# A change to a kernel

A Trainium2 kernel in raw Bass. Each change is traced through the code before it is run; then its result is given, and at the end why.

## The inputs

The reference program's inputs, by name, type and shape:

~~~text
x: float32 [8, 112, 256]
ctx_1024: float32 [8, 375, 256]
mask_1xSxS2_ik0: int32 [1, 112, 375]
mask_BxSxS2_ik1: int32 [8, 112, 375]
g_xattn: float32 [4]
g_ffn: float32 [4]
L0_xattn_qkv_w: float32 [768, 256]
L0_xattn_qkv_b: float32 [768]
L0_xattn_sa_out_w: float32 [256, 256]
L0_xattn_sa_out_b: float32 [256]
L0_xattn_in_proj_w: float32 [768, 256]
L0_xattn_in_proj_b: float32 [768]
L0_xattn_mha_out_w: float32 [256, 256]
L0_xattn_mha_out_b: float32 [256]
L0_xattn_lin1_w: float32 [1024, 256]
L0_xattn_lin1_b: float32 [1024]
L0_xattn_lin2_w: float32 [256, 1024]
L0_xattn_lin2_b: float32 [256]
L0_xattn_ln1_g: float32 [256]
L0_xattn_ln1_b: float32 [256]
L0_xattn_ln2_g: float32 [256]
L0_xattn_ln2_b: float32 [256]
L0_xattn_ln3_g: float32 [256]
L0_xattn_ln3_b: float32 [256]
L0_ffn_W_r: float32 [256, 256]
L0_ffn_W_k: float32 [256, 256]
L0_ffn_W_v: float32 [256, 256]
L0_ffn_mu_r: float32 [256]
L0_ffn_mu_k: float32 [256]
L1_xattn_Wq: float32 [256, 128]
L1_xattn_bq: float32 [128]
L1_xattn_Wk: float32 [256, 128]
L1_xattn_bk: float32 [128]
L1_xattn_Wv: float32 [256, 128]
L1_xattn_bv: float32 [128]
L1_xattn_Wo: float32 [128, 256]
L1_xattn_bo: float32 [256]
L1_ffn_gate_w: float32 [16, 256]
L1_ffn_Wg: float32 [16, 512, 256]
L1_ffn_Wu: float32 [16, 512, 256]
L1_ffn_Wd: float32 [16, 256, 512]
L1_ffn_Ws_g: float32 [512, 256]
L1_ffn_Ws_u: float32 [512, 256]
L1_ffn_Ws_d: float32 [256, 512]
L2_xattn_Wq: float32 [256, 256]
L2_xattn_bq: float32 [256]
L2_xattn_Wk: float32 [256, 256]
L2_xattn_bk: float32 [256]
L2_xattn_Wv: float32 [256, 256]
L2_xattn_bv: float32 [256]
L2_xattn_Wo: float32 [256, 256]
L2_xattn_bo: float32 [256]
L2_ffn_ln1_w: float32 [2, 256]
L2_ffn_ln1_b: float32 [2, 256]
L2_ffn_ln2_w: float32 [2, 256]
L2_ffn_ln2_b: float32 [2, 256]
L2_ffn_wq: float32 [2, 256, 256]
L2_ffn_wk: float32 [2, 256, 256]
L2_ffn_wv: float32 [2, 256, 256]
L2_ffn_wo: float32 [2, 256, 256]
L2_ffn_bq: float32 [2, 256]
L2_ffn_bk: float32 [2, 256]
L2_ffn_bv: float32 [2, 256]
L2_ffn_bo: float32 [2, 256]
L2_ffn_gate_w: float32 [2, 256, 8]
L2_ffn_gate_b: float32 [2, 8]
L2_ffn_e_w1: float32 [2, 8, 256, 1024]
L2_ffn_e_b1: float32 [2, 8, 1024]
L2_ffn_e_w2: float32 [2, 8, 1024, 256]
L2_ffn_e_b2: float32 [2, 8, 256]
L3_xattn_w_q: float32 [256, 1024]
L3_xattn_w_k: float32 [256, 1024]
L3_xattn_w_v: float32 [256, 1024]
L3_xattn_w_o: float32 [1024, 256]
L3_ffn_w_gate: float32 [1024, 256]
L3_ffn_w_up: float32 [1024, 256]
L3_ffn_w_down: float32 [256, 1024]
~~~

## The kernel

This version passes the check below. Parts that the changes do not touch are left out, as marked.

~~~python
from contextlib import ExitStack
import numpy as np
import concourse.bass as bass
from concourse import mybir
F32 = mybir.dt.float32
BF16 = mybir.dt.bfloat16
I32 = mybir.dt.int32
U32 = mybir.dt.uint32
ALU = mybir.AluOpType
ACT = mybir.ActivationFunctionType
AX_X = mybir.AxisListType.X
B, T, C = 8, 112, 256
S2 = 375
P = 128
# ... lines 15 to 27 left out
MAX_OF = -(-B * T // P)
TOK_SLOTS = 4
MAX_CHUNKS = (B * T * TOP2 + E2 * (P - 1)) // P
MIN_TURNS = -(-B * T * TOP2 // (P * TOK_SLOTS))
MAX_TURNS = -(-MAX_CHUNKS // TOK_SLOTS)
# ... lines 33 to 35 left out
ROWS = ["sa_b", "ln1_g", "ln1_b", "l0_bv", "l0_bo", "ln2_g", "ln2_b", "lin2_b", "ln3_g", "ln3_b",
# ... lines 37 to 44 left out
    def at(self, it, r=0, j=0):
# ... lines 46 to 60 left out
class Attention:
    def __init__(self, tiles, heads, d, keys, key_tiles, wq, wk, wv, bq=None, bk=None, bv=None,
# ... lines 63 to 70 left out
        self.steps = heads // self.group
        self.stay = 2 if self.paired and not self.whole_pairs else 1
        self.wq, self.wk, self.wv, self.bq, self.bk, self.bv = wq, wk, wv, bq, bk, bv
        self.mask, self.guard, self.scale = mask, guard, float(d) ** -0.5
# ... lines 75 to 77 left out
    def rows(self, s, j):
# ... lines 79 to 85 left out
def flamingo(nc, A, out):
    ctx = ExitStack()
    with ctx:
# ... lines 89 to 106 left out
        rows = sb("rows", [P, len(ROWS), C])
# ... lines 108 to 133 left out
        ids = sb("seq_experts", [T, B, TOP2], I32)
        b1q = sb("moe_b1", [P, SEQ_SLOTS, FF // P])
        tok_slot = sb("token_slots", [T, PAIRS], U32)
        tok_ids = sb("chunk_experts", [1, MAX_TURNS * TOK_SLOTS + 1], I32)
        tok_base = sb("chunk_rows", [1, MAX_TURNS * TOK_SLOTS + 4], I32)
# ... lines 139 to 147 left out
        LB = 4864
        arena = sb("arena", [P, LANES * LB])
# ... lines 150 to 184 left out
        off = {}
        for j in range(LANES):
# ... lines 187 to 190 left out
            off["n"] = at["n"] - 256 - j * LB
            E_odd.append(arena[:, j * LB + off["n"] + T:j * LB + off["n"] + T + S2])
            y.append(cut(arena, 256)[0:T, :])
            xT.append(three(cut(arena, 2 * T), 2))
            off["q"] = at["n"] - j * LB
# ... lines 196 to 198 left out
            off["e"] = at["n"] - j * LB
            E.append(cut(arena, 4 * T))
            off["p"] = at["n"] - j * LB
            PT.append(cut(arena, 4 * T))
            ga.append(arena[0:T, j * LB + off["e"]:j * LB + off["e"] + 512])
            off["s"] = at["n"] - j * LB
            spread.append(cut(arena, P)[0:T, :])
            at["n"] += at["n"] % 2
            off["c"] = at["n"] - j * LB
            cT.append(three(cut(arena, 2 * S2), 2))
            off["w"] = at["n"] - j * LB
            wide.append(cut(arena, 1024))
            accs.append(three(arena[0:T, j * LB + off["w"] + 256:j * LB + off["w"] + 256 + 2 * C], 2))
            assert at["n"] <= (j + 1) * LB, at["n"] - j * LB
        assert 2 * 2 * 4 * T <= off["e"] * 1
# ... lines 214 to 216 left out
        PT_all = lanes[:, :, off["p"]:off["p"] + 4 * T]
        PT_odd = [lanes[:, :, off["w"] + 2 * T:off["w"] + 5 * T],
                  stream[:, 24 * P:24 * P + LANES * 3 * T].rearrange("p (j w) -> p j w", j=LANES)]
        inv_all, OT_all = lanes[:, :, off["n"]:off["n"] + T], lanes[:, :, off["w"]:off["w"] + 8 * T]
# ... lines 221 to 234 left out
        n += LANES * FF
        x_rows = [[stream[0:T, n + j * 2 * C:n + j * 2 * C + C] for j in range(LANES)], xn]
        x_steps = [[stream[0:T, n + j * 2 * C + C:n + (j + 1) * 2 * C] for j in range(LANES)], y]
        assert n + LANES * 2 * C <= 8192
        assert off["w"] + 1024 + 20 * LANES <= LB
        tinies = [tiny, three(arena[0:T, off["w"] + 1024:off["w"] + 1024 + 20 * LANES], 20)]
        gate_bank, up_bank = [bank[0], bank[5], bank[2]], [bank[1], bank[6], bank[3]]
        x_turn_bank, turn_banks = [bank_bf[3], bank_bf[4]], [[bank_bf[4], bank_bf[4]], [bank_bf[4], bank_bf[3]]]
        down_banks = [[bank[7], bank[7]], [bank[7], bank[6]]]
        proj3_bank = [bank[7], bank[0], bank[2], bank[3]]
        gate_rows = [[arena[0:E2, j * LB + at_:j * LB + at_ + T] for j in range(LANES)]
                     for at_ in (off["s"], off["c"] + 520)]
        gate_rows_all = [lanes[0:E2, :, at_:at_ + T] for at_ in (off["s"], off["c"] + 520)]
        acc_pairs = [[lanes[0:T, 2 * h:2 * h + 2, off["w"] + 256 + it * C:off["w"] + 256 + (it + 1) * C]
                      for h in range(2)] for it in range(ITERS)]
        h2w = [three(arena[:, j * LB + off["c"]:j * LB + off["c"] + 2 * KC * T], 2) for j in range(LANES)]
        n = off["c"] + 72
        hrow = [three(arena[0:T, j * LB + n:j * LB + n + 2 * C], 2) for j in range(LANES)]
        n += 2 * C
        picks = arena[0:T, n:n + P].rearrange("t (g e) -> t g e", e=E2)
        picks_of = arena[0:T, n:n + P].rearrange("t (b k e) -> t b k e", k=TOP2, e=E2)
        before = arena[0:T, LB + n:LB + n + T]
        steps = arena[0:1, LB + n + T:LB + n + T + 30]
        groups_before = arena[:, 2 * LB + n:2 * LB + n + P]
        n += 3 * LB
        chunks_before = arena[0:E2, n:n + P]
        chunks_upto, whole = arena[0:E2, n + P:n + P + E2], arena[0:E2, n + P + E2:n + P + E2 + MAX_OF]
        of_expert = arena[:, n + P + 15:n + P + 15 + E2]
        assert n + P + 15 + E2 <= 3 * LB + off["w"]
        count = arena[:, 2048:2048 + T]
        place = arena[0:T, LB + 2048:LB + 2048 + P].rearrange("t (g e) -> t g e", e=E2)
        placef = arena[0:T, 2 * LB + 2048:2 * LB + 2048 + PAIRS]
# ... lines 267 to 272 stand in the diff
        SPARE = E2 * MAX_OF
        tok_hid = [arena[:, s * LB + 2048:s * LB + 2048 + 8 * P] for s in range(2)]
        tok_x = [arena[:, (2 + s) * LB + 2048:(2 + s) * LB + 2048 + C] for s in range(2)]
        tok_xT = [three(arena[:, (2 + s) * LB + 2048 + C:(2 + s) * LB + 2048 + 2 * C], 2) for s in range(2)]
        tok_y = [arena[:, (2 + s % 2) * LB + 2048 + (2 + s // 2) * C:(2 + s % 2) * LB + 2048 + (3 + s // 2) * C]
                 for s in range(TOK_SLOTS)]
        tok_got = stream[0:T, 4096:8192].rearrange("t (i j k c) -> t i j k c", i=ITERS, j=LANES, k=TOP2)
        def col(name, i=0, n=1):
            at_ = 0
            for k, v in COLS.items():
                if k == name:
                    return cols[:, at_ + i:at_ + i + n]
                at_ += v
        def row(name, n=T):
            return rows[0:n, ROWS.index(name), :]
        def row2(l, name, n=T):
            return rows[0:n, l * len(ROWS2) + ROWS2.index(name), :]
        NORM_A, NORM_B, NORM_A2, NORM_B2 = range(4)
        def f_norms(l):
            return (0, 2, 4, 5) if l == 0 else (0, 1, 2, 3)
        def norm_counts(n, of_x=1):
            m = n - of_x
            return dict(stats_done=m, var_ready=m, veps_ready=2 * m, rstd_ready=2 * m, normed=n)
        def attn_counts(a):
            m, g = a.tiles, a.tiles * a.steps
            return dict(kq_out=m, v_out=m, k_ready=0 if a.whole_pairs else m, q_ready=m, v_ready=m, scores=g,
                        v_split=m if a.paired else 0, rowmin_ready=g, probs=g, probs_turned=g, probs_T=g, probs_rest_T=g, probs_used=g,
                        rinv_ready=m * (2 if a.guard else 1), rinv_spread=m, rinv_out=m, rinv_T=m, o_T=m)
        def twice(r, j):
            return E_odd[j] if r % 2 else E[j]
        def turned_wide(r):
            return PT_odd[0] if r % 2 else PT_all
# ... lines 305 to 308 left out
        def no_mask(j):
            return zero_col[0:T, :].broadcast_to([T, S2])
# ... lines 311 to 347 left out
        p_m.append(phase(MAX_TURNS, lanes=1, tok_turned=TOK_SLOTS, tok_xT=TOK_SLOTS, tok_h_out=2 * TOK_SLOTS,
                         tok_gelu=2 * TOK_SLOTS, tok_y_out=TOK_SLOTS, tok_y_kept=TOK_SLOTS))
# ... lines 350 to 372 left out
        s_tw = [make(f"token_moe_weights_loaded{s}") for s in range(TOK_SLOTS)]
        s_xr = [make(f"token_rows_loaded{s}") for s in range(2)]
        s_yst = [make(f"token_outputs_stored{s}") for s in range(2)]
        s_route, s_rmm, s_tokadd, s_scat, s_zero, s_rconst, s_tid, s_picks, s_wo0 = (make(n) for n in (
# ... lines 377 to 392 left out
        def x_means(v, u, group):
# ... lines 394 to 396 left out
            turn_of = bass.ds(group * LANES, LANES)
# ... lines 398 to 400 left out
        def x_rstds(g, u, group):
            turn_of = bass.ds(group * LANES, LANES)
            wait_first(g, s_xveps, u + 1)
            g.tensor_tensor(x_rstd[:, turn_of], x_veps[:, turn_of], minus_half[0:T, :], ALU.pow).then_inc(s_xrstd, 1)
        def x_norm(v, k, p, it, dst):
            wait_first(v, s_xrstd, it + (use[k] + 1))
            for j in range(LANES):
                b = it * LANES + j
                v.tensor_scalar(dst(j), x_at(it, j), x_mean[:, bass.ds(b, 1)], x_rstd[:, bass.ds(b, 1)],
# ... lines 410 to 412 left out
        def norm_stats(v, p, it, r, src, ready=None):
# ... lines 414 to 437 left out
        def turn(pe, p, it, r, rn, src, idle=0, free=None):
# ... lines 439 to 494 left out
        def attend_tensor(pe, a, p, it, rx, keys_of, keys_ready, onto=None, free=None, ahead=0, last_step=None):
            def keys_queries(m, j):
# ... lines 497 to 503 left out
                else:
                    pe.wait_ge(*p["rowmin_ready"].at(it, m * a.steps - 1, j))
# ... lines 506 to 520 left out
            def scores_of(r):
                m, s = r // a.steps, r % a.steps
                for j in range(LANES):
                    rows = a.rows(s, j)
# ... lines 525 to 530 left out
                    if a.whole_pairs:
                        lhs, rhs = qT[j][rows, 0, :], split[j][rows, :, :]
                    else:
                        lhs = split[j][rows, a.odd(s, 0), :] if a.paired else qT[j][rows, 0, :]
                        rhs = kT[j][rows, 0:a.keys]
                    pe.matmul(bank_s[j][0:T, 0:a.group * a.keys], lhs, rhs, start=True, stop=True)\
                        .then_inc(p["scores"].sem, 1)
            def turn_probs(r):
                m, s = r // a.steps, r % a.steps
# ... lines 540 to 553 left out
            def outputs_of(r):
                m, s = r // a.steps, r % a.steps
# ... lines 556 to 562 left out
                for first in range(0, LANES, a.strips):
                    for i in range(n):
                        for j in range(first, min(first + a.strips, LANES)):
                            t, rows = 0 if a.whole_pairs else i, a.rows(s, j)
                            if a.paired:
                                e, f = a.odd(s, i), t * P + rows.start
                                v = a.by_parity[j][0:a.key_w, e, f:f + a.strip]
                            else:
                                v = V[j][0:a.key_w, t, rows]
                            last = pe.matmul(outs[rows, j * T:(j + 1) * T], v, a.turned(r)[0:a.key_w, j, i * T:(i + 1) * T],
# ... lines 573 to 586 left out
            for m in range(a.tiles):
                for s in range(a.steps):
                    r = m * a.steps + s
                    if s >= 2:
                        outputs_of(r - 2)
                    if s + 1 < a.steps:
# ... lines 593 to 627 left out
        def attend_vector(v, a, p, it, between=None, ahead=0, last_step=None):
# ... lines 629 to 647 left out
            def keep_v(m, j):
# ... lines 649 to 653 left out
                else:
                    bv = a.bv[0:a.key_w, m * P:(m + 1) * P].unsqueeze(1).broadcast_to([a.key_w, a.key_tiles, P])
# ... lines 656 to 668 left out
            def keep_rest(r):
# ... lines 670 to 672 left out
                if a.whole_pairs:
                    if r % a.steps + 1 < a.steps and (between is None or r not in between):
# ... lines 675 to 681 left out
            def invert_sums(m):
                v.wait_ge(*p["probs"].at(it, (m + 1) * a.steps - 1, LANES - 1))
# ... lines 684 to 689 left out
            def scale_heads(m):
                v.wait_ge(*p["probs_used"].at(it, (m + 1) * a.steps - 1))
# ... lines 692 to 700 left out
            for m in range(a.tiles):
                for s in range(a.steps):
                    r = m * a.steps + s
                    if s:
                        keep_rest(r - 1)
                    if s + 1 < a.steps:
# ... lines 707 to 728 left out
        def attend_scalar(act, a, p, it, ahead=0, own=()):
# ... lines 730 to 739 left out
            def exps(r, j):
                act.wait_ge(*p["rowmin_ready"].at(it, r, j))
                for i in range(a.group):
                    ks, h, n = slice(i * a.keys, (i + 1) * a.keys), a.head(r % a.steps, j, i), r % 2 * 2 + i
# ... lines 744 to 747 left out
            def keep_probs(r):
                if a.whole_pairs and r % a.steps + 1 < a.steps and r not in own:
# ... lines 750 to 765 left out
            for m in range(a.tiles):
                for s in range(a.steps):
                    r = m * a.steps + s
# ... lines 769 to 785 left out
        def attend_gpsimd(g, a, p, it, between=None):
            for m in range(a.tiles):
                if a.paired:
                    for j in range(LANES):
                        g.wait_ge(*p["v_ready"].at(it, m, j))
                        n = a.key_tiles
                        g.tensor_tensor(a.by_parity[j][0:a.key_w, :, 0:n * P].rearrange("s e (k f) -> s e k f", k=n),
                                        V[j][0:a.key_w, 0:n, :].unsqueeze(1).broadcast_to([a.key_w, 2, n, P]),
                                        parity_row[0:a.key_w, :, :].unsqueeze(2).broadcast_to([a.key_w, 2, n, P]),
# ... lines 795 to 798 left out
                for j in range(LANES):
                    last = g.tensor_copy(three(spread[j], a.heads),
                                         rinv[:, j, 0:a.heads].unsqueeze(2).broadcast_to([T, a.heads, a.d]))
# ... lines 802 to 809 left out
        def project_out(pe, p, it, r, w, ready, onto=False, stop=True, lanes_of=range(LANES), to=bank_s):
# ... lines 811 to 813 left out
                for c in range(n):
                    last = pe.matmul(to[j][0:T, 0:C], OT[j][:, c, :], w[:, c, :], start=(c == 0 and not onto),
                                     stop=(stop and c == n - 1))
                last.then_inc(p["proj_out"].sem, 1)
        def x_at(it, j):
            return X[:, it * LANES + j, :]
        def add_gated(v, p, it, src, gate, ready):
            for j in range(LANES):
                v.wait_ge(*ready(j))
                v.scalar_tensor_tensor(x_at(it, j), src(j), gates[0:T, gate:gate + 1], x_at(it, j), ALU.mult,
                                       ALU.add).then_inc(p["x_added"].sem, 1)
        at["n"] = 0
        xnT_all = cut(arena, KC * B * T).rearrange("p (k b t) -> p k b t", k=KC, b=B)
        hbuf = [arena[:, at["n"] + h * 4 * T:at["n"] + (h + 1) * 4 * T] for h in range(2)]
        assert at["n"] + 8 * T <= off["c"]
        xn_all = cut(arena, B * C)[0:T, :].rearrange("t (b c) -> t b c", b=B)
        sel = cut(arena, CAP * P)[0:T, :].rearrange("t (c g) -> t c g", c=CAP)
        selw = cut(arena, CAP * P)[0:T, :].rearrange("t (g c) -> t g c", c=CAP)
        n = off["c"] + 2 * S2
        expert_rows = arena[0:T, n:n + 2 * B * C].rearrange("s (b h f) -> s b h f", b=B, h=2)
        at["n"] = n + 2 * B * C
        assert at["n"] <= LB + off["c"]
        taken = cut(arena, KC * E1 * B * CAP).rearrange("p (k e n) -> p k e n", k=KC, e=E1)
        eo = cut(arena, E1 * C)[0:T, :].rearrange("s (e c) -> s e c", e=E1)
        selT = cut(arena, B * 2 * T)[0:T, :].rearrange("s (b h t) -> s b h t", b=B, h=2)
        assert at["n"] <= 3 * LB + off["c"]
        score = cut(arena, B * E1)[0:T, :].rearrange("t (b e) -> t b e", b=B)
        scoreT, scoreT2 = cut(arena, T), cut(arena, T)
        top16, topi16, topf = cut(arena, 16), cut(arena, 16, U32), cut(arena, CAP)
        rsc = cut(arena, 4 * LANES)[0:T, :].rearrange("t (n j) -> t n j", n=4)
        assert at["n"] <= LANES * LB, at["n"]
# ... lines 845 to 852 stand in the diff
                    three(region[:, n + 2048:n + 3072], 4))
        def moe_slot(s):
            if s < 2:
                return (three(stream[:, s * 4096:s * 4096 + 2048], 2),
                        three(stream[:, s * 4096 + 2048:s * 4096 + 4096], 8))
            n = (s - 2) * 2 * LB
            return three(arena[:, n:n + 2048], 2), three(arena[:, n + LB:n + LB + 2048], 8)
        def seq_hid(s):
            return arena[:, s * LB + 2048:s * LB + 2048 + 8 * T]
        ctx_turn = {"l0": 0, "l1": 1, "l2": 2, "l3": 3}
        def ctx_ready(which):
            return lambda it, j: (s_ctx[j], it * 16 + (ctx_turn[which] * ITERS * 16 + 16))
        end = {k: (v.sem, v.base + n) for k, (v, n) in {
            "l0x": (p_l0x["x_added"], B), "l0f": (p_l0f["x_added"], B), "l1x": (p_l1x["x_added"], B),
            "sh": (p_sh["added"], B), "l2x": (p_l2x["x_added"], B), "l3x": (p_l3x["x_added"], B),
            "l3f": (p_l3f["x_added"], B), "f0": (p_f[0]["acc_ready"], B), "f1": (p_f[1]["acc_ready"], B),
            "m1": (p_m[1]["added"], ITERS * SEQ_ITEMS)}.items()}
        block = ctx.enter_context(nc.Block())
        @block.sync
        def _(sp):
            def load(dst, src, s):
                sp.dma_start(dst, src).then_inc(s, 16)
            def weight(dst, name, s):
                load(dst, A[name].rearrange("(k p) n -> p k n", p=P), s)
            def context(which, it, j, before=None):
                if before is not None:
                    sp.wait_ge(*before)
                load(cT[j], A["ctxT"][:, it * LANES + j, :].rearrange("(k p) s -> p k s", p=P), s_ctx[j])
            load(X[:, 0:LANES, :], A["x"][0:LANES].rearrange("b t c -> t b c"), s_x)
            load(ident[:, :], A["identity"], s_x)
            load(cols[:, :], A["columns"], s_x)
            load(gates[:, :], A["gates"].partition_broadcast(P), s_x)
            for dst, name in ((w_sv, "l0_wsv"), (w_so, "l0_wso")):
                weight(dst, name, s_wl0)
            load(rows[:, 0:7, :], A["rows"][0:7].partition_broadcast(P), s_wl0)
            load(X[:, LANES:, :], A["x"][LANES:].rearrange("b t c -> t b c"), s_raw3)
            for dst, name in ((w_q0, "l0_wq"), (w_k0, "l0_wk"), (w_v0, "l0_wv")):
                weight(dst, name, s_wl3)
            for j in range(LANES):
                context("l0", 0, j)
            load(rows[:, 7:, :], A["rows"][7:].partition_broadcast(P), s_const)
            load(causal[:, :], A["causal"], s_const)
            load(iota[:, :], A["iota"], s_const)
            load(iota8[:, :], A["iota8"].partition_broadcast(T), s_const)
            load(gate_b[:, :, :], A["moe_gate_b"].partition_broadcast(T), s_const)
            for dst, name in ((w_o0, "l0_wo"), (w_l1, "l0_w1"), (w_l2, "l0_w2"), (w_r, "l0_wr"),
                              (w_k, "l0_wkk"), (w_v, "l0_wvv"), (w_q1, "l1_wq"), (w_k1, "l1_wk"),
                              (w_v1, "l1_wv"), (w_o1, "l1_wo")):
                weight(dst, name, s_wo0)
            for dst, name in ((w_sg, "ws_g"), (w_su, "ws_u"), (w_sd, "ws_d"), (w_gate1, "l1_gate"),
                              (w_q2, "l2_wq"), (w_k2, "l2_wk"), (w_v2, "l2_wv"), (w_o2, "l2_wo"),
# ... lines 904 to 911 stand in the diff
                load(wg, A["e_wg"][e].rearrange("(k p) n -> p k n", p=P), s_ew[s])
                load(wu, A["e_wu"][e].rearrange("(k p) n -> p k n", p=P), s_ew[s])
                load(wd, A["e_wd"][e].rearrange("(k p) n -> p k n", p=P), s_ew[s])
            for s in range(2):
                expert(s, s)
            for j in range(LANES):
                context("l0", 1, j, p_l0x["v_out"].at(0, a0.tiles - 1, j))
            sp.wait_ge(*end["l0x"])
            load(maskb[0].bitcast(I32), A["mask1"][0], s_const)
            for j in range(LANES):
                context("l1", 0, j, p_l0x["v_out"].at(1, a0.tiles - 1, j))
            for j in range(LANES):
                context("l1", 1, j, p_l1x["v_out"].at(0, a1.tiles - 1, j))
            sp.wait_ge(*end["l1x"])
            load(rows[:, 0:2 * len(ROWS2), :], A["rows2"].partition_broadcast(P), s_rows2)
            for e in range(2, EX_SLOTS):
                expert(e, e)
            def rows_of_turn(i):
                sp.wait_ge(s_stored, 16 * EX_SLOTS * (i + 1))
                for e in range(i * EX_SLOTS, (i + 1) * EX_SLOTS):
                    h, n = e // HALF_E, e % HALF_E
                    load(expert_rows[n * CAP:(n + 1) * CAP, :, h, :], scratch[e].rearrange("b c f -> c b f"), s_rows_in)
            sp.wait_ge(s_selTk, B)
            for i in range(1, E1 // EX_SLOTS):
                for s in range(EX_SLOTS):
                    sp.wait_ge(*p_ex["e_out"].at(i - 1, 0, s))
                    expert(i * EX_SLOTS + s, s)
            for i in range(E1 // EX_SLOTS):
                rows_of_turn(i)
            for j in range(LANES):
                context("l2", 0, j)
            def chosen(l, s, sem, e):
                w1, w2 = moe_slot(s)
                load(w1, A["moe_w1"][l, bass.ds(e, 1)].rearrange("o (k p) n -> p (o k) n", p=P), sem)
                load(w2, A["moe_w2"][l, bass.ds(e, 1)].rearrange("o (k p) n -> p (o k) n", p=P), sem)
                load(b1q[:, s, :], A["moe_b1"][:, l, bass.ds(e * E2, E2)], sem)
            sp.wait_ge(*end["sh"])
            for it in range(ITERS):
                for j in range(LANES):
                    if it:
# ... lines 952 to 958 stand in the diff
            load(raw3[1], A["raw_u"], s_raw3)
            for dst, name in ((w_q3, "l3_wq"), (w_k3, "l3_wk"), (w_v3, "l3_wv"), (w_o3, "l3_wo")):
                weight(dst, name, s_wl3)
            for dst, name in ((w_f[1][0], "f1_wq"), (w_f[1][1], "f1_wk"), (w_f[1][2], "f1_wv"),
                              (w_f[1][3], "f1_wo"), (w_f[1][4], "f1_gate")):
                weight(dst, name, s_wf1)
            for dst, name in ((before, "before"), (steps, "steps"), (groups_before, "groups_before"),
                              (chunks_before, "chunks_before"), (chunks_upto, "chunks_upto"), (whole, "whole"),
                              (of_expert, "of_expert")):
                load(dst, A[name], s_rconst)
            def chunk_expert(it, r):
                e = sp.value_load(tok_ids[0:1, bass.ds(it * TOK_SLOTS + r, 1)], min_val=0, max_val=E2 - 1)
                chosen(0, r, s_tw[r], e)
            sp.wait_ge(s_tid, 2)
            turns = sp.value_load(tok_ids[0:1, MAX_TURNS * TOK_SLOTS:MAX_TURNS * TOK_SLOTS + 1], min_val=MIN_TURNS,
                                  max_val=MAX_TURNS)
            chunk_expert(0, 0)
            chunk_expert(0, 1)
            sp.wait_ge(s_scat, 16 * PAIRS)
            for r in range(2, TOK_SLOTS):
                if r == 2:
                    sp.wait_ge(*end["f0"])
                chunk_expert(0, r)
            with sp.Fori(1, turns) as it:
                for r in range(TOK_SLOTS):
                    sp.wait_ge(*p_m[0]["tok_y_out"].at(it - 1, r))
                    chunk_expert(it, r)
            load(raw3[2], A["raw_d"], s_raw3)
            def seq_expert(it, r):
                e = sp.value_load(ids[0:1, bass.ds(it * LANES + r // TOP2, 1), r % TOP2], min_val=0, max_val=E2 - 1)
                chosen(1, r % SEQ_SLOTS, s_qw[r % SEQ_SLOTS], e)
# ... lines 990 to 1006 left out
            for it in range(ITERS):
                for j in range(LANES):
                    sp.wait_ge(*p_l3f["x_added"].at(it, 0, j))
                    b = it * LANES + j
                    load(out[b], X[:, b, :], s_out)
            sp.wait_ge(s_out, 16 * B)
        @block.gpsimd
        def _(g):
# ... lines 1015 to 1045 left out
                    g.tensor_tensor(xa[j], xn[j], row("ln2_g"), ALU.mult).then_inc(p["residual"].sem, 1)
                for j in range(LANES):
                    g.wait_ge(*p["residual"].at(it, 0, j))
                    g.tensor_tensor(xa[j], xa[j], made[:, 2, :], ALU.add).then_inc(p["residual"].sem, 1)
                norm_rstd(g, p, it, 2)
            chain(p_l0f, 0, name="l0f")
            chain(p_l1x, 0, a1, name="l1x")
            x_rstds(g, use["rt"] + 1, 1)
            x_rstds(g, use["l2x"], 0)
            g.wait_ge(s_set, 4)
            def rstds_twice(group):
                of, n = slice(group * LANES, (group + 1) * LANES), 4 + 5 * group
                a, b = tiny[:, 15, :], tiny[:, 18, :]
                g.wait_ge(s_xrstd, use["f0"] + group + 1)
                g.tensor_tensor(a, x_rstd[:, of], x_rstd[:, of], ALU.mult).then_inc(s_half, 1)
                g.wait_ge(s_half, n + 1)
                g.tensor_tensor(b, a, x_mv[:, :, 1], ALU.mult).then_inc(s_half, 1)
                g.wait_ge(s_half, n + 2)
                g.tensor_scalar(a, b, EPS, None, ALU.add).then_inc(s_half, 1)
                g.wait_ge(s_half, n + 3)
                g.tensor_tensor(b, a, minus_half[0:T, :], ALU.pow).then_inc(s_half, 1)
                g.wait_ge(s_half, n + 4)
                g.tensor_tensor(tiny[:, 16 + group, :], b, x_rstd[:, of], ALU.mult).then_inc(s_half, 1)
            p = p_l2x
            x_rstds(g, use["l2x"] + 1, 1)
            attend_gpsimd(g, a2, p, 0)
            x_rstds(g, use["l2x"] + 2, 0)
            rstds_twice(0)
            attend_gpsimd(g, a2, p, 1)
            x_rstds(g, use["f0"] + 1, 1)
            rstds_twice(1)
            p = p_f[0]
# ... lines 1078 to 1084 stand in the diff
                for j in range(LANES):
                    for k in range(TOP2):
# ... lines 1087 to 1093 stand in the diff
                return g.value_load(tok_base[0:1, bass.ds(it * TOK_SLOTS + r, 1)], min_val=0, max_val=SPARE * P)
            def chunk_rows(at_, r):
# ... lines 1096 to 1102 stand in the diff
                chunk_rows(begin[r], r)
            for r in range(2):
                at_ = rows_at(0, r + 2)
                wait_first(g, *p_m[0]["tok_turned"].at(0, r))
                chunk_rows(at_, r)
            with g.Fori(0, turns) as it:
                for r in range(TOK_SLOTS):
# ... lines 1110 to 1116 stand in the diff
            def gather(i):
# ... lines 1118 to 1124 stand in the diff
                for j in range(LANES):
                    g.wait_ge(s_yg[j], TOP2 * 16)
                gather(1)
            p = p_f[1]
            gather(0)
            norm_rstd(g, p, 0, NORM_A)
            attend_gpsimd(g, af[1], p, 0, {0: gather_rest, 1: lambda: norm_rstd(g, p, 0, NORM_B)})
            norm_rstd(g, p, 0, NORM_A2)
            attend_gpsimd(g, af[1], p, 1)
            norm_rstd(g, p, 0, NORM_B2)
            g.wait_ge(s_wmean, 2)
            g.wait_ge(*p_f[1]["g_out"].at(ITERS - 1, 0, LANES - 1))
            for i in range(3):
                g.tensor_scalar(raw3[i], raw3[i], wabs[:, 2, i:i + 1], ROUND, ALU.mult, ALU.add).then_inc(s_tern, 1)
            for i in range(3):
                g.wait_ge(s_tern, i + 1)
                g.tensor_scalar(raw3[i], raw3[i], -ROUND, 1.0, ALU.add, ALU.min).then_inc(s_tern, 1)
            for i in range(3):
                g.wait_ge(s_tern, 3 + i + 1)
                if i == 2:
                    g.wait_ge(s_tern, 7)
                g.tensor_scalar(tern[i], raw3[i], -1.0, None, ALU.max).then_inc(s_tern, 1)
            x_rstds(g, use["l3x"], 0)
            chain(p_l3x, 0, a3, name="l3x")
            x_rstds(g, use["l3f"] + 1, 1)
        @block.scalar
        def _(act):
            act.wait_ge(s_x, 16 * 4)
            act.activation(gates[:, :], gates[:, :], ACT.Tanh).then_inc(s_folded, 1)
            act.wait_ge(s_fold, 1)
            act.copy(sv_T, three(bank[1], 4)).then_inc(s_folded, 1)
# ... lines 1156 to 1159 left out
            act.copy(rows[0:T, 0, :], bank[3][0:T, 0:C]).then_inc(s_folded, 1)
# ... lines 1161 to 1179 left out
            for it in range(ITERS):
                p = p_l0f
                for h in range(2):
                    act.wait_ge(*p["turned"].at(it, 0, 2 * h + 1))
                    for i in range(4):
                        last = act.activation(pair_of(h, off["e"] + i * T + 1, T - 1),
# ... lines 1186 to 1267 left out
            for l in range(2):
                p = p_f[l]
                first2 = f_norms(l)[NORM_A2]
                for it in range(ITERS):
# ... lines 1272 to 1275 left out
                    if l == 0 and it:
                        act.wait_ge(s_rmm, 1)
                        act.copy(count[0:P // 2, :], bank[4][0:P // 2, 0:T]).then_inc(s_route, 1)
# ... lines 1279 to 1294 left out
                act.copy(count, bank[0][:, 0:T]).then_inc(s_route, 1)
# ... lines 1296 to 1298 left out
                act.wait_ge(s_tid, 2)
                turns = act.value_load(tok_ids[0:1, MAX_TURNS * TOK_SLOTS:MAX_TURNS * TOK_SLOTS + 1], min_val=MIN_TURNS,
                                       max_val=MAX_TURNS)
                with act.Fori(0, turns) as it:
                    for r in range(TOK_SLOTS):
# ... lines 1304 to 1342 left out
        def _(pe):
            pe.wait_ge(s_x, 16 * 4)
            pe.wait_ge(s_set, 1)
            for e in range(2):
                last = pe.matmul(bank[0][:, e * P:(e + 1) * P], parity[:, e:e + 1].broadcast_to([P, P]), ident[:, :],
# ... lines 1348 to 1365 left out
            for m in range(KC):
                last = pe.matmul(bank[3][0:T, 0:C], col("l0_sv", m).broadcast_to([P, T]), w_so[:, m, :], start=False,
                                 stop=(m == KC - 1))
            last.then_inc(s_fold, 1)
            def turn_rows_of(dst, names):
                for n, i in enumerate(names):
                    for c in range(KC):
                        k = n * KC + c
                        last = pe.matmul(dst[:, k:k + 1], rows[0:1, i, c * P:(c + 1) * P], one_col[0:1, 0:1], start=True,
# ... lines 1375 to 1465 left out
            for c in range(CAP):
                last = pe.matmul(bank[4 + c // 4][0:T, c % 4 * P:(c % 4 + 1) * P],
                                 topf[:, c:c + 1].broadcast_to([P, T]), ident[:, :], start=True, stop=True)
# ... lines 1469 to 1537 left out
            def add_gate_bias(p, l, it):
# ... lines 1539 to 1552 left out
                for j in range(LANES):
                    pe.matmul(bank[7 - j // 2][0:T, j % 2 * C:(j % 2 + 1) * C], gate_rows[l][j], rows[0:E2, 12 + l, :],
# ... lines 1555 to 1591 left out
            def slots_of(i, to):
# ... lines 1593 to 1596 left out
                pe.matmul(to[0:T, 0:P // 2], whole_of.broadcast_to([E2, T]), chunks_before[:, of], start=False,
                          stop=True).then_inc(s_rmm, 1)
            for l in range(2):
# ... lines 1600 to 1602 left out
                for it in range(ITERS):
# ... lines 1604 to 1610 left out
                    if l == 0 and it:
                        pe.wait_ge(s_picks, TOP2)
                        pe.matmul(bank[4][0:P // 2, 0:T], picked[:, 0:P // 2], one_col[0:T, 0:1].broadcast_to([T, T]),
                                  start=True, stop=True).then_inc(s_rmm, 1)
                        pe.wait_ge(s_rconst, 16 * 7)
                        pe.wait_ge(s_route, 2)
                        slots_of(0, bank[5])
                    if l == 1:
                        turn_second(it)
                        pe.wait_ge(*p["hmean_ready"].at(it))
                        for j in range(LANES):
                            last = matmuls(pe, bank[7][0:T, 256 + j * E2:256 + (j + 1) * E2],
                                           [(hmean[:, 1, j, c:c + 1].broadcast_to([P, T]), w_f[1][4][:, c, :])
# ... lines 1624 to 1646 left out
                pe.matmul(bank[0][:, 0:T], picked, one_col[0:T, 0:1].broadcast_to([T, T]), start=True,
                          stop=True).then_inc(s_rmm, 1)
                pe.wait_ge(s_route, 6)
                slots_of(1, bank[2])
                pe.matmul(bank[1][0:E2, 0:T], of_expert, count, start=True, stop=True).then_inc(s_rmm, 1)
                pe.wait_ge(s_route, 11)
                pe.matmul(bank[3][0:T, 0:E2], used.broadcast_to([E2, T]), chunks_upto, start=True, stop=True)
                pe.matmul(bank[3][0:T, E2:2 * E2], used.broadcast_to([E2, T]), ident[0:E2, 0:E2], start=True,
# ... lines 1655 to 1657 left out
                def turn_rows(it, r):
                    pe.wait_ge(s_xr[r % 2], it * (8 * TOK_SLOTS) + (r // 2 + 1) * 16)
# ... lines 1660 to 1683 left out
                pe.wait_ge(s_tid, 2)
                turns = pe.value_load(tok_ids[0:1, MAX_TURNS * TOK_SLOTS:MAX_TURNS * TOK_SLOTS + 1], min_val=MIN_TURNS,
                                      max_val=MAX_TURNS)
# ... lines 1687 to 1691 left out
                with pe.Fori(0, turns) as it:
                    chunk_hidden(it, 0)
                    for r in range(TOK_SLOTS):
                        if r + 1 < TOK_SLOTS:
# ... lines 1696 to 1700 left out
                pe.matmul(bank[5][:, 0:3], one_col[:, 0:1].broadcast_to([P, P]), wabs[:, 0, :], start=True,
# ... lines 1702 to 1789 left out
        def _(v):
# ... lines 1791 to 1804 left out
            def mix_rows(it, h):
                v.wait_ge(*p_l0f["mixed_prev"].at(it, h))
                for i in range(4):
                    last = v.scalar_tensor_tensor(
                        pair_of(h, (off["q"] if i < 2 else off["p"]) + i % 2 * T, T),
                        psum[:, 4 + 2 * h:6 + 2 * h, i % 2 * T:(i % 2 + 1) * T], col("mu_r", i),
                        pair_of(h, off["e"] + i * T, T), ALU.mult, ALU.add)
                last.then_inc(p_l0f["mixed"].sem, 1)
            for it in range(ITERS):
# ... lines 1814 to 1822 left out
                for j in range(LANES):
                    if j == 2 and it == ITERS - 1:
                        v.memset(lanes[:, :, off["e"]:off["e"] + 4 * T].rearrange("p j (i t) -> p j i t", t=T)[:, :, :, 0:1],
# ... lines 1826 to 1889 left out
            v.tensor_scalar(maskb[0], maskb[0].bitcast(I32), 0.0, BIG, ALU.is_equal, ALU.mult).then_inc(s_set, 1)
# ... lines 1891 to 1936 left out
            v.tensor_tensor(selw.rearrange("t g c -> t c g"), sel, score.rearrange("t b e -> t (b e)").unsqueeze(1).broadcast_to([T, CAP, P]),
# ... lines 1938 to 1965 left out
            for it in range(ITERS):
# ... lines 1967 to 1970 left out
                for j in range(LANES):
                    v.wait_ge(s_maskl[j], it * 16 + 16)
                    v.tensor_scalar(maskb[j], maskb[j].bitcast(I32), 0.0, BIG, ALU.is_equal, ALU.mult)\
# ... lines 1974 to 1980 left out
            def gates_first(p, l, it):
                if l == 1:
                    v.wait_ge(*p["g_out"].at(it, 0, LANES - 1))
                    v.tensor_tensor(gsm[:, 0, :, :], three(bank[7][0:T, 256:256 + LANES * E2], LANES),
                                    gate_b[:, 1, :].unsqueeze(1).broadcast_to([T, LANES, E2]), ALU.add)\
# ... lines 1986 to 2003 left out
            def gates_second(p, l, it):
                of = slice(it * LANES, (it + 1) * LANES)
                v.wait_ge(*p["g_topf"].at(it))
                for k in range(TOP2):
                    chosen_k = picks_of[:, of, k, :] if l == 0 else gsm[:, 2 + k, :, :]
                    last = v.tensor_tensor(chosen_k, iota8[:, :].unsqueeze(1).broadcast_to([T, LANES, E2]),
                                           gsm[:, 5, :, k:k + 1].broadcast_to([T, LANES, E2]), ALU.is_equal)
# ... lines 2011 to 2022 left out
                for k in range(TOP2):
                    chosen_k = picks_of[:, of, k, :] if l == 0 else gsm[:, 2 + k, :, :]
                    v.tensor_tensor(gsm[:, 2 + k, :, :], chosen_k,
                                    tiny[:, 3 + k, :].unsqueeze(2).broadcast_to([T, LANES, E2]), ALU.mult)\
# ... lines 2027 to 2032 left out
            def add_tokens(it, j):
                v.wait_ge(s_yg[j], TOP2 * (it + 1) * 16)
                for k in range(TOP2):
                    if k:
                        v.wait_ge(s_tokadd, it * SEQ_ITEMS + TOP2 * j + 1)
                    v.scalar_tensor_tensor(accs[j][:, it, :], tok_got[:, it, j, k, :], cw[:, it * LANES + j, k:k + 1],
# ... lines 2039 to 2058 left out
            def slots_of(i, src, products, done):
                of, half = slice(i * SEQ_ITEMS, (i + 1) * SEQ_ITEMS), P // 2
                v.wait_ge(s_rmm, products)
                v.tensor_tensor(place[:, of, :], src[0:T, 0:half].rearrange("t (g e) -> t g e", e=E2), picks[:, of, :],
                                ALU.mult).then_inc(s_route, 1)
                v.wait_ge(s_route, done + 1)
                v.tensor_reduce(placef[:, of], place[:, of, :], AX_X, ALU.add).then_inc(s_route, 1)
                v.wait_ge(s_route, done + 2)
                v.tensor_copy(tok_slot[:, of], placef[:, of]).then_inc(s_route, 1)
# ... lines 2068 to 2097 left out
            for l in range(2):
# ... lines 2099 to 2118 left out
                if l == 0:
                    v.memset(whole_of, float(MAX_OF)).then_inc(s_route, 1)
# ... lines 2121 to 2128 left out
                            if it and r == 0:
                                x_norm(v, "l3x", p_l3x, 0, acc(0))
                        add_l2_ffn(it)
                        if it == 0:
                            x_stats(v, use["l3x"], 0, lambda j: (s_gadd, j + 1))
                    continue
                slots_of(1, bank[2], 4, 6)
                v.wait_ge(s_rmm, 5)
                v.tensor_scalar(fill, whole, bank[1][0:E2, 0:1], None, ALU.is_lt).then_inc(s_route, 1)
                v.wait_ge(s_route, 10)
                v.tensor_reduce(used, fill, AX_X, ALU.add).then_inc(s_route, 1)
                v.wait_ge(s_rmm, 6)
                n = MAX_TURNS * TOK_SLOTS
                v.tensor_tensor(held[:, 0:n, :], bank[3][0:1, 0:E2].unsqueeze(1).broadcast_to([1, n, E2]),
                                steps[:, 0:n].unsqueeze(2).broadcast_to([1, n, E2]), ALU.is_le).then_inc(s_route, 1)
                v.tensor_scalar(held[:, n:n + 1, 0:MAX_TURNS].rearrange("o c e -> o (c e)"), steps[:, n:n + MAX_TURNS],
                                bank[3][0:1, E2 - 1:E2], None, ALU.is_lt).then_inc(s_route, 1)
                v.tensor_scalar(chunks_left, bank[3][0:1, E2:2 * E2], -1.0, float(MAX_OF), ALU.mult, ALU.add)\
                    .then_inc(s_route, 1)
                v.wait_ge(s_route, 13)
                v.tensor_reduce(idf[:, 0:n], held[:, 0:n, :], AX_X, ALU.add)
                v.tensor_reduce(idf[:, n:n + 1], held[:, n, 0:MAX_TURNS], AX_X, ALU.add).then_inc(s_tid, 1)
                v.wait_ge(s_tid, 1)
                v.tensor_scalar(tok_ids[:, :], idf[:, 0:n + 1], float(E2 - 1), None, ALU.min).then_inc(s_tid, 1)
                v.wait_ge(s_route, 14)
                v.tensor_tensor(held[:, 0:n, :], held[:, 0:n, :], chunks_left.unsqueeze(1).broadcast_to([1, n, E2]),
                                ALU.mult).then_inc(s_route, 1)
                v.wait_ge(s_route, 15)
                v.tensor_reduce(basef[:, 0:n], held[:, 0:n, :], AX_X, ALU.add).then_inc(s_route, 1)
                v.wait_ge(s_route, 16)
                v.tensor_tensor(basef[:, 0:n], basef[:, 0:n], steps[:, 0:n], ALU.add).then_inc(s_route, 1)
# ... lines 2160 to 2165 stand in the diff
                p = p_m[0]
                def keep_rows(it, r):
                    v.wait_ge(*p["tok_turned"].at(it, r))
                    if r >= 2:
                        v.wait_ge(*p["tok_h_out"].at(it, 2 * (r - 2) + 1))
                    for c in range(KC):
                        last = v.tensor_scalar(tok_xT[r % 2][:, c, :], bank[6 + r % 2][:, c * P:(c + 1) * P],
                                               normf[:, 2, c:c + 1], normf[:, 3, c:c + 1], ALU.mult, ALU.add)
                    last.then_inc(p["tok_xT"].sem, 1)
                keep_rows(0, 0)
                keep_rows(0, 1)
                with v.Fori(0, turns) as it:
                    for r in range(TOK_SLOTS):
                        keep_rows(it, r + 2)
                        v.wait_ge(*p["tok_y_out"].at(it, r))
                        if r >= 2:
                            v.wait_ge(s_yst[r % 2], it * (8 * TOK_SLOTS) + r // 2 * 16)
                        v.tensor_copy(tok_y[r], bank[4 + r % 2][:, 0:C]).then_inc(p["tok_y_kept"].sem, 1)
                v.wait_ge(s_raw3, 64)
                for i in range(3):
                    v.tensor_reduce(wabs[:, 0, i:i + 1], raw3[i], AX_X, ALU.add, apply_absolute_value=True)\
                        .then_inc(s_abs, 1)
                v.wait_ge(s_wsum, 2)
                v.tensor_scalar(wabs[:, 1, :], bank[5][:, 0:3], 1.0 / (C * FF), EPS, ALU.mult, ALU.max).then_inc(s_wmean, 1)
                v.wait_ge(s_wmean, 1)
                v.reciprocal(wabs[:, 2, :], wabs[:, 1, :]).then_inc(s_wmean, 1)
                v.tensor_tensor(ffn_out_scale[:, :], wabs[:, 1, 2:3], gates[:, 7:8], ALU.mult).then_inc(s_wmean, 1)
                v.tensor_tensor(cube_scale[:, 0:1], wabs[:, 1, 0:1], wabs[:, 1, 0:1], ALU.mult).then_inc(s_wmean, 1)
                v.wait_ge(s_wmean, 4)
                v.scalar_tensor_tensor(cube_scale[:, 1:2], cube_scale[:, 0:1], 1.0 / 127.0 ** 3, wabs[:, 1, 1:2],
                                       ALU.mult, ALU.mult).then_inc(s_wmean, 1)
# ... lines 2197 to 2345 left out
def _lay_out(i):
# ... lines 2347 to 2356 left out
    a["steps"] = np.concatenate([np.arange(MAX_TURNS * TOK_SLOTS), np.arange(MAX_TURNS) * TOK_SLOTS])\
# ... lines 2358 to 2365 left out
    a["zeros"] = np.zeros((P, C), np.float32)
# ... lines 2367 to 2408 left out
    a["rows"] = np.stack([r[n] for n in ROWS])
    a["rows2"] = np.stack([f("L2_ffn_" + n)[l] for l in range(2) for n in ROWS2])
    return a
def kernel(**inputs):
# ... lines 2413 to 2416 left out
    for name, a in _lay_out(inputs).items():
        a = np.ascontiguousarray(a)
        arrays["in_" + name] = a
        aps[name] = nc.dram_tensor("in_" + name, a.shape, mybir.dt.from_np(a.dtype), kind="ExternalInput").ap()
    out = nc.dram_tensor("out_x", (B, T, C), F32, kind="ExternalOutput").ap()
    flamingo(nc, aps, out)
    return run_bass_kernel_spmd(nc, [arrays], core_ids=[0]).results[0]["out_x"]
~~~

## The check

Each version is built for the chip and then run in the instruction-level simulator with its race detector on. The run must end, and the outputs must be finite and agree with the reference within bounds. A version can fail by a data race, a semaphore race, a deadlock, NaN or inf, wrong values, a read of memory that it has not written, or a refusal by the build. The simulator fills memory that was never written with NaN and refuses most reads of bytes that still belong to an earlier tile.

## Change 1, to the kernel above

~~~diff
--- before.py
+++ after.py
@@ -267,6 +267,8 @@
         fill, used = arena[0:E2, 3 * LB + 2048:3 * LB + 2048 + MAX_OF], arena[0:E2, 3 * LB + 2060:3 * LB + 2061]
         held = arena[0:1, 3 * LB + 2100:3 * LB + 2100 + 240].rearrange("o (c e) -> o c e", e=E2)
         idf = arena[0:1, 3 * LB + 2400:3 * LB + 2430]
+        tok_put = arena[0:1, LB + off["w"] + 1024:LB + off["w"] + 1024 + MAX_TURNS * TOK_SLOTS].bitcast(I32)
+        past_use = arena[0:1, LB + off["w"] + 1050:LB + off["w"] + 1050 + MAX_TURNS * TOK_SLOTS]
         whole_of = arena[0:E2, 3 * LB + 2062:3 * LB + 2063]
         chunks_left = arena[0:1, 3 * LB + 2064:3 * LB + 2064 + E2]
         basef = arena[0:1, 3 * LB + 2432:3 * LB + 2462]
@@ -845,8 +847,7 @@
         at["n"] = 6144
         rxT = [three(cut(stream, KC * T), KC) for _ in range(LANES)]
         scratch = nc.dram_tensor("expert_out", (E1, B, CAP, C), F32, kind="Internal").ap()
-        tok_rows = nc.dram_tensor("token_rows", ((SPARE + 1) * P, C), F32, kind="Internal").ap()
-        tok_outs = nc.dram_tensor("token_outputs", ((SPARE + 1) * P, C), F32, kind="Internal").ap()
+        tok_rows = nc.dram_tensor("token_rows", ((SPARE + 2) * P, C), F32, kind="Internal").ap()
         def expert_slot(s):
             n, region = s % 2 * 3072, stream if s < 2 else region0
             return (three(region[:, n:n + 1024], 2), three(region[:, n + 1024:n + 2048], 2),
@@ -904,8 +905,8 @@
                               (w_f[0][0], "f0_wq"), (w_f[0][1], "f0_wk"), (w_f[0][2], "f0_wv"),
                               (w_f[0][3], "f0_wo"), (w_f[0][4], "f0_gate")):
                 weight(dst, name, s_wl1)
-            def clear(rows):
-                load(rows.rearrange("(c p) f -> c p f", p=P), A["zeros"].unsqueeze(0).broadcast_to([SPARE + 1, P, C]),
+            def clear_rows():
+                load(tok_rows.rearrange("(c p) f -> c p f", p=P), A["zeros"].unsqueeze(0).broadcast_to([SPARE + 2, P, C]),
                      s_zero)
             def expert(e, s):
                 wg, wu, wd = expert_slot(s)
@@ -952,7 +953,8 @@
                         context("l2", it, j, p_l2x["v_out"].at(0, a2.tiles - 1, j))
                         sp.wait_ge(*p_l2x["rowmin_ready"].at(0, a2.tiles * a2.steps - 1, j))
                     load(maskb[j].bitcast(I32), A["mask2"][it * LANES + j], s_maskl[j])
-                clear((tok_rows, tok_outs)[it])
+                if it:
+                    clear_rows()
             sp.wait_ge(*end["l2x"])
             load(rows[0:E2, 12:14, :], A["moe_b2"], s_rows2)
             load(raw3[0], A["raw_g"], s_raw3)
@@ -1078,7 +1080,7 @@
             for it in range(ITERS):
                 attend_gpsimd(g, af[0], p, it)
                 norm_rstd(g, p, 0, it)
-            g.wait_ge(s_zero, 32)
+            g.wait_ge(s_zero, 16)
             for i in range(ITERS):
                 g.wait_ge(s_route, 5 if i == 0 else 9)
                 g.wait_ge(*p["normed"].at(0, f_norms(0)[NORM_A2 + i], LANES - 1))
@@ -1087,7 +1089,7 @@
                         n = (i * LANES + j) * TOP2 + k
                         g.indirect_dma_start(tok_rows, bass.IndirectOffsetOnAxis(ap=tok_slot[:, n:n + 1], axis=0),
                                              hrow[j][:, i, :], None).then_inc(s_scat, 16)
-            g.wait_ge(s_tid, 3)
+            g.wait_ge(s_tid, 4)
             turns = g.value_load(tok_ids[0:1, MAX_TURNS * TOK_SLOTS:MAX_TURNS * TOK_SLOTS + 1], min_val=MIN_TURNS,
                                  max_val=MAX_TURNS)
             def rows_at(it, r):
@@ -1096,7 +1098,7 @@
                 g.dma_start(tok_x[r % 2], tok_rows[bass.ds(at_, P), :]).then_inc(s_xr[r % 2], 16)
             def keep_outputs(it, n, at_):
                 wait_first(g, *p_m[0]["tok_y_kept"].at(it, n))
-                g.dma_start(tok_outs[bass.ds(at_, P), :], tok_y[n]).then_inc(s_yst[n % 2], 16)
+                g.dma_start(tok_rows[bass.ds(at_, P), :], tok_y[n]).then_inc(s_yst[n % 2], 16)
             begin = [rows_at(0, r) for r in range(2)]
             g.wait_ge(s_scat, 16 * PAIRS)
             for r in range(2):
@@ -1110,7 +1112,8 @@
                     at_ = rows_at(it, r + 4)
                     wait_first(g, *p_m[0]["tok_turned"].at(it, r + 2))
                     chunk_rows(at_, r)
-                    keep_outputs(it, r, rows_at(it, r))
+                    keep_outputs(it, r, g.value_load(tok_put[0:1, bass.ds(it * TOK_SLOTS + r, 1)], min_val=0,
+                                                     max_val=(SPARE + 1) * P))
             for s in range(2):
                 wait_first(g, s_xr[s], turns * (8 * TOK_SLOTS) + 32)
                 wait_first(g, s_yst[s], turns * (8 * TOK_SLOTS))
@@ -1118,7 +1121,7 @@
                 for j in range(LANES):
                     for k in range(TOP2):
                         n = (i * LANES + j) * TOP2 + k
-                        g.indirect_dma_start(tok_got[:, i, j, k, :], None, tok_outs,
+                        g.indirect_dma_start(tok_got[:, i, j, k, :], None, tok_rows,
                                              bass.IndirectOffsetOnAxis(ap=tok_slot[:, n:n + 1], axis=0))\
                             .then_inc(s_yg[j], 16)
             def gather_rest():
@@ -2160,6 +2163,12 @@
                 v.wait_ge(s_route, 17)
                 v.tensor_scalar(tok_base[:, n:n + 4], steps[:, 0:4], 0.0, float(SPARE * P), ALU.mult, ALU.add)
                 v.tensor_scalar(tok_base[:, 0:n], basef[:, 0:n], float(SPARE), float(P), ALU.min, ALU.mult)\
+                    .then_inc(s_tid, 1)
+                v.tensor_scalar(past_use, basef[:, 0:n], float(SPARE), None, ALU.is_ge).then_inc(s_route, 1)
+                v.wait_ge(s_route, 18)
+                v.tensor_tensor(basef[:, 0:n], basef[:, 0:n], past_use, ALU.add).then_inc(s_route, 1)
+                v.wait_ge(s_route, 19)
+                v.tensor_scalar(tok_put[:, 0:n], basef[:, 0:n], float(SPARE + 1), float(P), ALU.min, ALU.mult)\
                     .then_inc(s_tid, 1)
                 v.wait_ge(s_tid, 2)
                 turns = v.value_load(tok_ids[0:1, n:n + 1], min_val=MIN_TURNS, max_val=MAX_TURNS)
~~~

### Trace

1. Hunks in order.
- Names: `tok_put` (24 int32) and `past_use` (24 fp32), on partition 0 in the tail of lane 1 of `arena`.
- DRAM: `tok_outs` goes and `tok_rows` grows by one chunk of 128 rows.
- `clear(rows)` becomes `clear_rows()` over SPARE + 2 chunks, on `s_zero`.
- The call moves under `if it:`, so it runs once.
- The gpsimd wait on `s_zero` drops from 32 to 16.
- The gpsimd wait on `s_tid` rises from 3 to 4.
- `keep_outputs` stores into `tok_rows`.
- The store's row comes from `tok_put`, bounded by (SPARE + 1) * P.
- The gather reads `tok_rows`.
- Vector gets three more instructions, `s_route` 18 and 19, and `s_tid` 4.

2. Constants. PAIRS is B * TOP2 = 16, with TOP2 = 2. `held` has 240 elements in rows of E2, and `steps` has 30 columns, so n = 24, MAX_TURNS = 6 and E2 = 8. MAX_OF = 896/128 = 7, SPARE = 56, MAX_CHUNKS = 2808 // 128 = 21 and MIN_TURNS = 4. `tok_rows` therefore has 58 chunks, 0 to 57.

3. Do the new names overlap live bytes? Lane 1 starts at LB, and `wide` ends at off["w"] + 1024. `tok_put` holds [1024, 1048) past off["w"] and `past_use` [1050, 1074), so they are disjoint. `assert off["w"] + 1024 + 20 * LANES <= LB` gives room for 80. `tinies[1]` uses the same offset in lane 0, with no LB. The assert on off["e"] gives off["e"] >= 1792, so off["c"] >= 2816 and the tail starts at 4590 or later. `tok_hid[1]` ends at 3072, `moe_slot` at 2048 and `place` at 2176. `steps` starts at off["c"] + 696 and ends at off["c"] + 726, below off["w"]. `accs`, `OT_all` and `PT_odd[0]` stop inside the 1024 columns of `wide`. Among printed views only the expert phase's long cuts, such as `taken`, reach this tail, and that phase ends before layer 2. Left-out lines may hold other views, which is not guessed at.

4. Are the new bytes written before they are read? `past_use` is written whole, 24 wide, and read after `v.wait_ge(s_route, 18)`. `tok_put[:, 0:n]` is written whole under `s_tid` 4. The gpsimd loads index it * 4 + r, at most 5 * 4 + 3 = 23. All 24 exist.

5. Count `s_route`. The memset and the first count copy make 2, `slots_of(0)` makes 5, the second count makes 6, and `slots_of(1)` makes 9. `fill` is 10, `used` 11, the two `held` writes and `chunks_left` 14, the product 15, and the reduce and add 17. The added writes are 18 and 19, by the same queue in order. Printed waits elsewhere stop at 11 on the tensor engine and 9 on gpsimd, so no older threshold can be met by them.

6. Count `s_tid`. `idf` makes 1, `tok_ids` 2, `tok_base` 3 and `tok_put` 4. The other engines wait for 2 and read only `tok_ids`. Gpsimd reads `tok_base` and `tok_put` only after 4.

7. Is the in-place `basef` update safe? `tok_base` reads the old value under wait 17, and so does `past_use`. The add waits for 18, whose producer is later than the `tok_base` write in a queue the Trainium skill (PSUM) calls strict FIFO, so the old value has been consumed. The last reader waits for 19, the wait the skill's VectorE page asks for on a same-engine read after write. `basef` sits under `tok_xT[1]` (3 * LB + 2304 to 2560), which only vector's later `keep_rows` writes. `tok_x[1]` ends at 2304.

8. Operand legality. The operands are fp32 in SBUF starting at partition 0, with an int32 output through `bitcast(I32)`. The largest value is 57 * 128 = 7296, exact in fp32.

9. Do the rows come out right? A used chunk has base = step + the sum of (7 - used) over passed experts, that is 7e plus a local index, below 56 and distinct. There `past_use` is 0 and put = base * 128, equal to the read row. A chunk past use has every expert passed: step + 56 - total, with step >= total, so base >= 56. The read clamps to chunk 56; the store adds 1 and clamps to 57. Example with total 18 and turns 5: step 17 reads and writes one used chunk, while steps 18 and 19 read 56 and write 57.

10. Can a store overtake a load of the same chunk? In the first trip, r = 0, the load of chunk 4 is issued, then chunk 0 is stored. The store of chunk 0 waits for `tok_y_kept`, which follows `tok_y_out` and the transpose that waited for `s_xr[0]` at 16, when all bytes of that load had landed. Each used chunk is loaded once. In a middle trip, it = 2 loads positions 12 to 15 while storing 8 to 11, which are different chunks. In the last trip the prefetch indexes turns * 4 onward, all at or past total, so it reads chunk 56; entries 24 to 27 are also set to SPARE * P. No store goes to 56, so prefetch and store never meet. This is where a single spare chunk would have collided.

11. Two stores to chunk 57 in the last turn can be in flight together, because r and r + 1 have no wait between them. The separate `tok_outs` received the same unordered pair on its chunk 56, in the same trips with the same data, so the diff neither adds nor removes such a pair. No `tok_slot` value reaches chunk 57 and nothing loads it, so no result depends on it. It remains a small doubt about the detector.

12. Clear, scatter, gather. `clear_rows` runs once, so `s_zero` ends at 16, matching the wait; the old 32 matched two calls. The outer dimension is 58, so by the engine-count rule 2 engines carry the copy; even one descriptor per row would be about 3,712 descriptors each, below 65,535. The scatter follows this wait, and loads follow `s_scat` at 16 * PAIRS. Unfilled rows of used chunks are still zero when their chunk is loaded. Gathers follow the waits on `s_yst[s]` at turns * 32, two stores of 16 per slot per turn, so every store has landed.

13. Could the removal of `tok_outs` leave a name behind? All printed uses of `tok_outs` and `clear` are edited; left-out lines cannot be checked. `tok_y` reuse still rests on `v.wait_ge(s_yst[r % 2], ...)`, unchanged.

14. Weighing. No certain fault was found. The riskiest new access is the store into `tok_rows` beside the prefetch loads; the `past_use` add with the clamp to SPARE + 1 closes it for spare chunks, and the `tok_y_kept` wait closes it for used ones. The remaining risks are an unseen tenant of the lane 1 tail and the repeated chunk 57 stores. The forecast is a pass.

Verdict before the run: it passes the check (chance of passing: 88 in 100).

### Result

The version passed the check. It also gave the right result on a Trainium2 chip.

## Why change 1 passed

A near version failed with a data race:

~~~text
RaceCondition: Single-core race (core 0)
WRITE(arena) without proper synchronization with prior op READ(arena) which is DVE instruction #1451, but this WRITE is only synchronized with DVE instructions through #1450.
Prior Instruction I-15788 : DVE TensorScalarPtr wait:S[routing_step]>=17 out=[dt.int32@chunk_rows_set+24:[[28, 1], [1, 4]]] in=[dt.float32@arena_set+8560:[[19456, 1], [1, 4]], 0, 7168] op0=AluOpType.mult reverse0=False op1=AluOpType.add reverse1=False apply_transpose=False is_tensor_scalar_addr=False is_scalar_tensor_tensor=False is_tensor_tensor_scan=False negate_second_output=False 
[cut]
~~~

From that version to this one:

~~~diff
--- before.py
+++ after.py
@@ -269,4 +269,5 @@
         idf = arena[0:1, 3 * LB + 2400:3 * LB + 2430]
         tok_put = arena[0:1, LB + off["w"] + 1024:LB + off["w"] + 1024 + MAX_TURNS * TOK_SLOTS].bitcast(I32)
+        past_use = arena[0:1, LB + off["w"] + 1050:LB + off["w"] + 1050 + MAX_TURNS * TOK_SLOTS]
         whole_of = arena[0:E2, 3 * LB + 2062:3 * LB + 2063]
         chunks_left = arena[0:1, 3 * LB + 2064:3 * LB + 2064 + E2]
@@ -2164,7 +2165,7 @@
                 v.tensor_scalar(tok_base[:, 0:n], basef[:, 0:n], float(SPARE), float(P), ALU.min, ALU.mult)\
                     .then_inc(s_tid, 1)
-                v.tensor_scalar(steps[:, 0:n], basef[:, 0:n], float(SPARE), None, ALU.is_ge).then_inc(s_route, 1)
+                v.tensor_scalar(past_use, basef[:, 0:n], float(SPARE), None, ALU.is_ge).then_inc(s_route, 1)
                 v.wait_ge(s_route, 18)
-                v.tensor_tensor(basef[:, 0:n], basef[:, 0:n], steps[:, 0:n], ALU.add).then_inc(s_route, 1)
+                v.tensor_tensor(basef[:, 0:n], basef[:, 0:n], past_use, ALU.add).then_inc(s_route, 1)
                 v.wait_ge(s_route, 19)
                 v.tensor_scalar(tok_put[:, 0:n], basef[:, 0:n], float(SPARE + 1), float(P), ALU.min, ALU.mult)\
~~~

The easiest place to break is the scratch for the 0/1 flag made by `ALU.is_ge`. The near version put it in `steps[:, 0:n]`. The message's prior instruction adds 7168 (56 * 128), waits for `S[routing_step]>=17` and writes at `chunk_rows_set+24`. That is `v.tensor_scalar(tok_base[:, n:n + 4], steps[:, 0:4], 0.0, float(SPARE * P), ALU.mult, ALU.add)`. It reads `steps` and has no increment. The flag write came two instructions later with no wait between, so nothing ordered it behind that read. The message decides this: vector program order alone is not accepted there as synchronisation.

The passing version writes `past_use`, at `LB + off["w"] + 1050`. Offset 8560 less LB (4864) gives 3696 = off["c"] + 696, so off["c"] is 3000, off["w"] is 3750 and `past_use` covers 4800 to 4824 of lane 1. `steps` covers 3696 to 3726, so the two are apart.

The other overwrite, of `basef`, follows `v.wait_ge(s_route, 18)`. That increment comes from the flag instruction, which stands after both `tok_base` writes, and the detector accepts the order. Whether the near version's write would spoil data on a chip was not run.

The trace in hindsight. The forecast was right. Steps 3, 4 and 7 decided it: the tail columns are free among printed views, and the in-place `basef` add sits behind the wait for 18. The trace did not remark that the `tok_base[:, n:n + 4]` read of `steps` carries no increment, which is what the near version hit; the passing version does not write `steps` there. Steps 3 and 13 left unseen views and unseen uses of `tok_outs` open; the pass shows no fault from them in the run made. Step 11's unordered stores to chunk 57 raised no report, but the result does not print the chunk total, so whether two such stores were in flight stays open.

To carry over. When scratch space is reused on one engine, list every earlier reader of those bytes, including instructions without an increment, and find the wait before the overwrite that covers each.
